# A change to a kernel

A Trainium2 kernel in Tile for eight cores. Each change is traced through the code before it is run; then its result is given, and at the end why.

## The inputs

From the reference program:

~~~python
kernel_name = 'mk_adaln_d1_jaxref_r4_cf851a'
_drawn_inputs = setup_float32
def setup_float32(seed: int=0):
    np.random.seed(seed)
    _w = jnp.asarray
    def _L0_attn_setup():
        import jax, jax.numpy as jnp
        import numpy as np
        B, SQ, H = (2, 512, 512)
        NH = 16
        HN = H // NH
        key = jax.random.key(0)
        ks = jax.random.split(key, 6)
        query = jax.random.normal(ks[0], (B, SQ, H), dtype=jnp.float32)
        k_in = jax.random.normal(ks[1], (B, SQ, H), dtype=jnp.float32)
        v_in = jax.random.normal(ks[2], (B, SQ, H), dtype=jnp.float32)
        Wqkv = jax.random.normal(ks[3], (3 * H, H), dtype=jnp.float32) * (1.0 / np.sqrt(H))
        Wproj = jax.random.normal(ks[4], (H, H), dtype=jnp.float32) * (1.0 / np.sqrt(H))
        bproj = jnp.zeros((H,), dtype=jnp.float32)
        return {'query': query, 'key': k_in, 'value': v_in, 'Wqkv': Wqkv, 'Wproj': Wproj, 'bproj': bproj}
    _L0_attn_in = _L0_attn_setup()
    def _L0_ffn_setup():
        import jax, jax.numpy as jnp
        import numpy as np
        B, S, D, H = (4, 512, 512, 2048)
        def fwht(x):
            orig_shape = x.shape
            n = orig_shape[-1]
            x = x.reshape(-1, n)
            h = 1
            while h < n:
                xb = x.reshape(-1, n // (2 * h), 2, h)
                a = xb[:, :, 0, :]
                b = xb[:, :, 1, :]
                x = jnp.stack([a + b, a - b], axis=2).reshape(-1, n)
                h *= 2
            scale = jnp.asarray(1.0 / np.sqrt(n), dtype=x.dtype)
            return (x * scale).reshape(orig_shape)
        key = jax.random.key(0)
        kx, k1, k2, k3 = jax.random.split(key, 4)
        x = jax.random.normal(kx, (B, S, D), dtype=jnp.float32)
        W1 = jax.random.normal(k1, (H, D), dtype=jnp.float32) * (1.0 / np.sqrt(D))
        W2 = jax.random.normal(k2, (D, H), dtype=jnp.float32) * (1.0 / np.sqrt(H))
        W3 = jax.random.normal(k3, (H, D), dtype=jnp.float32) * (1.0 / np.sqrt(D))
        return {'x': x, 'W1': W1, 'W2': W2, 'W3': W3}
    _L0_ffn_in = _L0_ffn_setup()
    _L0_c = _w((lambda *s: np.random.randn(*s).astype(np.float32) * 0.05)(2, 512))
    _L0_wmod = _w((lambda *s: np.random.randn(*s).astype(np.float32) * 0.05)(512, 6 * 512) * 512 ** (-0.5))
    _d = {'L0_attn_query': _L0_attn_in['query'], 'L0_attn_key': _L0_attn_in['key'], 'L0_attn_value': _L0_attn_in['value'], 'L0_attn_Wqkv': _L0_attn_in['Wqkv'], 'L0_attn_Wproj': _L0_attn_in['Wproj'], 'L0_attn_bproj': _L0_attn_in['bproj'], 'L0_ffn_W1': _L0_ffn_in['W1'], 'L0_ffn_W2': _L0_ffn_in['W2'], 'L0_ffn_W3': _L0_ffn_in['W3'], 'L0_c': _L0_c, 'L0_wmod': _L0_wmod}
    _x0 = _d['L0_attn_query']
    _d['L0_attn_query'] = jax.random.normal(jax.random.fold_in(jax.random.key(0), 1), (2, 2048, 512), dtype=_x0.dtype)
    del _x0
    return _d
def setup_float32(seed=0):
    import zlib
    import numpy as np
    out = dict(_drawn_inputs(seed))
    spreads = {'L0_attn_bproj': (0.0, 1.191)}
    factors = {'L0_attn_Wqkv': 3.951, 'L0_attn_Wproj': 3.93}
    for name, (base, spread) in spreads.items():
        noise = np.random.default_rng([zlib.crc32(name.encode()), seed]).standard_normal(out[name].shape)
        drawn = base * np.exp(spread * noise) if base else spread * noise
        out[name] = jnp.asarray(drawn.astype(out[name].dtype))
    for name, factor in factors.items():
        out[name] = (out[name] * factor).astype(out[name].dtype)
    return out
def setup_inputs():
    return {k: jnp.asarray(v).astype(jnp.bfloat16) for k, v in setup_float32(0).items()}
~~~

## The kernel

This version passes the check below.

~~~python
import contextlib
import numpy as np
import ml_dtypes
import concourse.bass as bass
import concourse.tile as tile
from concourse import mybir
BF = mybir.dt.bfloat16
F32 = mybir.dt.float32
AF = mybir.ActivationFunctionType
ALU = mybir.AluOpType
ET = mybir.EngineType
GROUPS = [list(range(8))]
NORM = 1.0 / float(np.sqrt(32.0))
SHIFT = 62.0
EPS = 1e-5
PIECES = [(0, 64), (512, 64), (1024, 64), (1536, 32), (1792, 32)]
PIECE_OF = [0, 0, 1, 1, 2, 2, 3, 4]
LAST_QC = (1, 3, 5, 6, 7)
def input_shard_spec():
    eight = ("core_a", "core_b", "hbm")
    return {
        "L0_ffn_W1": (eight, None),
        "L0_ffn_W3": (eight, None),
        "L0_ffn_W2": (eight, None),
        "L0_attn_Wproj": (eight, None),
    }
def _hadamard(n):
    h = np.ones((1, 1), np.float32)
    while h.shape[0] < n:
        h = np.block([[h, h], [h, -h]])
    return h
def kernel(tc, ins, outs):
    nc = tc.nc
    out = outs[0]
    x = ins["L0_attn_query"]
    xf = x[:, :, :].rearrange("b t d -> (b t) d")
    wqkv = ins["L0_attn_Wqkv"]
    wmod = ins["L0_wmod"]
    cin = ins["L0_c"]
    ident_d = nc.inline_tensor(np.eye(128, dtype=np.float32).astype(ml_dtypes.bfloat16), "ident_const")
    had_d = nc.inline_tensor(_hadamard(128).astype(ml_dtypes.bfloat16), "had_const")
    pid = nc.partition_id()
    b_own = pid // 4
    half = (pid // 2) % 2
    par = pid % 2
    with contextlib.ExitStack() as st:
        const = st.enter_context(tc.sbuf_pool(name="const", bufs=1))
        work = st.enter_context(tc.sbuf_pool(name="work", bufs=2))
        ppool = st.enter_context(tc.sbuf_pool(name="ppool", bufs=2))
        psum = st.enter_context(tc.psum_pool(name="psum", bufs=1))
        pv = {}
        spool = [None, None]
        rot = [["MA", "MB"], 0]
        held = [None]
        def open_phase(name, banks):
            if spool[0] is not None:
                spool[1].close()
            spool[1] = contextlib.ExitStack()
            spool[0] = spool[1].enter_context(tc.psum_pool(name=name, bufs=1))
            rot[0] = banks
            rot[1] = 0
        slow = {}
        last = [None]
        now = [0]
        pending = {}
        def mtile(shape, dtype, name):
            banks = rot[0]
            order = [banks[(rot[1] + i) % len(banks)] for i in range(len(banks))]
            order = [t for t in order if t != held[0]]
            tag = next((t for t in order if slow.get(t, 0) <= now[0]), order[0])
            rot[1] = banks.index(tag) + 1
            last[0] = tag
            slow.pop(tag, None)
            if tag in pending:
                pending.pop(tag)()
            return (psum if tag in ("MA", "MB") else spool[0]).tile(shape, dtype, name=name, tag=tag)
        def hold():
            held[0] = last[0]
        def release():
            held[0] = None
        st.callback(lambda: spool[1].close())
        open_phase("psA", ["MA", "MC"])
        xb = [const.tile([128, 8, 512], BF, name=f"xb{i}", tag="og", bufs=2) for i in range(2)]
        wm = [const.tile([128, 4, 512], BF, name=f"wm{i}", tag="fw", bufs=2) for i in range(2)]
        wmr = const.tile([128, 4, 256], BF, name="wmr")
        call = const.tile([12, 128], BF, name="call")
        ident = const.tile([128, 128], BF, name="ident")
        had = const.tile([128, 128], BF, name="had")
        bp = const.tile([1, 512], BF, name="bp")
        xr = const.tile([128, 5, 512], BF, name="xr")
        def load_x(eng, n0, n):
            eng.dma_start(
                out=xb[n0 // 8][:, n0 % 8 : n0 % 8 + n, :],
                in_=xf[bass.ds(b_own * 2048 + 128 * n0, 128 * n), :].rearrange("(n p) d -> p n d", p=128),
            )
        load_x(nc.sync, 0, 2)
        load_x(nc.scalar, 2, 2)
        nc.gpsimd.dma_start(out=call[0:4, :], in_=cin[bass.ds(b_own, 1), :].rearrange("b (k p) -> (b k) p", p=128))
        nc.gpsimd.dma_start(out=call[4:12, :], in_=cin[:, :].rearrange("b (k p) -> (b k) p", p=128))
        nc.gpsimd.dma_start(out=ident[:], in_=ident_d[:, :])
        for i in range(2):
            nc.scalar.dma_start(
                out=wm[i][:], in_=wmod[:, 512 * i : 512 * i + 512].rearrange("(k p) n -> p k n", p=128)
            )
        WT = const.tile([128, 4, 4, 96], BF, name="WT")
        base = (half * 8 + par) * 96
        for i in range(4):
            nc.sync.dma_start_transpose(out=WT[:, :, i, :], in_=wqkv[bass.ds(base + 192 * i, 96), :])
        load_x(nc.sync, 4, 4)
        load_x(nc.sync, 8, 4)
        load_x(nc.sync, 12, 4)
        mhalf = const.tile([128, 4], F32, name="mhalf")
        nc.vector.memset(mhalf[:], -0.5)
        Vaug = const.tile([128, 16, 4, 33], BF, name="Vaug")
        nc.vector.memset(Vaug[:, :, :, 32:33], 1.0)
        ones = const.tile([1, 128], BF, name="ones")
        nc.vector.memset(ones[:], 1.0)
        warm = const.tile([128, 512], BF, name="warm")
        nc.vector.memset(warm[:], 0.0)
        hT = const.tile([128, 4, 2048], BF, name="hT")
        mv = const.tile([128, 16, 2], F32, name="mv")
        KT = const.tile([128, 2048], BF, name="KT")
        QT = const.tile([128, 2048], BF, name="QT")
        WR = const.tile([128, 4, 3, 128], BF, name="WR")
        sT = const.tile([128, 12], BF, name="sT")
        msc = const.tile([128, 8], F32, name="msc")
        def pe_warm(n):
            wt = psum.tile([128, 512], F32, name="wt", tag="PV")
            for _ in range(n):
                nc.tensor.matmul(wt[:], warm[:, 0:128], warm[:], start=True, stop=True)
        xns = {}
        def ln_chunk(j):
            xc = xb[j // 2][:, 4 * (j % 2) : 4 * (j % 2) + 4, :]
            xn = work.tile([128, 4, 512], BF, name="xn")
            stt = work.tile([128, 4, 6], F32, name="stt")
            ve = work.tile([128, 4], F32, name="ve")
            rs = work.tile([128, 4], F32, name="rs")
            for t in range(4):
                nc.vector.bn_stats(stt[:, t, :], xc[:, t, :])
                nc.vector.bn_aggr(mv[:, 4 * j + t, :], stt[:, t, :])
                yield
            nc.vector.tensor_scalar(ve[:], mv[:, 4 * j : 4 * j + 4, 1], EPS, None, op0=ALU.add)
            nc.gpsimd.tensor_tensor(rs[:], ve[:], mhalf[:], ALU.pow)
            yield
            for t in range(4):
                n = 4 * j + t
                nc.vector.tensor_scalar(
                    xn[:, t, :], xc[:, t, :], mv[:, n, 0:1], rs[:, t : t + 1], op0=ALU.subtract, op1=ALU.mult
                )
                if t % 2:
                    yield
            xns[j] = xn
        def h_chunk(j, engs):
            xn = xns.pop(j)
            for c2 in range(2):
                T = mtile([128, 2, 512], BF, "T")
                for c in range(2):
                    ch = 2 * c2 + c
                    for t in range(4):
                        nc.tensor.transpose(
                            T[:, c, 128 * t : 128 * t + 128], xn[:, t, 128 * ch : 128 * ch + 128], ident[:]
                        )
                    if c == 0:
                        hold()
                        yield ("c", 512)
                release()
                for c in range(2):
                    ch = 2 * c2 + c
                    o = hT[:, ch, 512 * j : 512 * j + 512]
                    if engs[ch] == "a":
                        nc.scalar.activation(
                            out=o, in_=T[:, c, :], func=AF.Identity, scale=msc[:, 4 + ch : 5 + ch], bias=msc[:, ch : ch + 1]
                        )
                    else:
                        nc.vector.tensor_scalar(
                            o, T[:, c, :], msc[:, 4 + ch : 5 + ch], msc[:, ch : ch + 1], op0=ALU.mult, op1=ALU.add
                        )
                yield ("c", 512)
        def mod_own():
            th = const.tile([12, 128], F32, name="th")
            nc.scalar.activation(out=th[:], in_=call[:], func=AF.Tanh, scale=0.5)
            sl = const.tile([12, 128], F32, name="sl")
            slb = const.tile([12, 128], BF, name="slb")
            nc.vector.scalar_tensor_tensor(sl[:], th[:], 1.0, call[:], op0=ALU.add, op1=ALU.mult)
            nc.vector.tensor_scalar(slb[:], sl[:], 0.5, None, op0=ALU.mult)
            yield
            ps_c = mtile([128, 12], BF, "ps_c")
            nc.tensor.transpose(ps_c[:], slb[:], ident[0:12, 0:12])
            nc.vector.tensor_copy(sT[:], ps_c[:])
            yield
            ps_m = mtile([128, 8], F32, "ps_m")
            for m in range(8):
                for k in range(4):
                    nc.tensor.matmul(
                        ps_m[:, m : m + 1],
                        wm[m // 4][:, k, 128 * (m % 4) : 128 * (m % 4) + 128],
                        sT[:, k : k + 1],
                        start=(k == 0),
                        stop=(k == 3),
                    )
            nc.vector.tensor_copy(msc[:, 0:4], ps_m[:, 0:4])
            nc.vector.tensor_scalar(msc[:, 4:8], ps_m[:, 4:8], 1.0, None, op0=ALU.add)
        def reorder_w():
            for t, eng in ((1, nc.scalar), (0, nc.gpsimd), (2, nc.scalar)):
                o = WR[:, :, t, :].rearrange("p c (i d) -> p c i d", i=4)
                i = WT[:, :, :, 32 * t : 32 * t + 32]
                if eng is nc.scalar:
                    eng.copy(o, i)
                else:
                    eng.tensor_copy(o, i)
        W13s = const.tile([128, 2, 4, 256], BF, name="W13s")
        W2s = const.tile([128, 16, 64], BF, name="W2s")
        Wps = const.tile([128, 4, 64], BF, name="Wps")
        W13 = const.tile([128, 8, 2, 4, 256], BF, name="W13")
        W2g = const.tile([128, 8, 16, 64], BF, name="W2g")
        PM = const.tile([128, 8, 512], BF, name="PM")
        pms = const.tile([128, 512], BF, name="pms")
        ga = const.tile([128, 512], F32, name="ga")
        gb = const.tile([128, 512], F32, name="gb")
        cb1 = const.tile([128, 512], F32, name="cb1")
        sb = const.tile([128, 512], F32, name="sb")
        def broadcast(dst, src, pattern="R p f -> S p R f", stream=None):
            with tc.collective(replica_groups=GROUPS, shared_outs=[dst], sems=1, stream=stream) as cc:
                inc = cc.remote_dma_broadcast_einops(dst, src, remote_sem=cc.sems[0], repeat=pattern)
                cc.wait_inc(cc.sems[0], inc, acquire=[dst])
        def weights_load():
            nc.sync.dma_start_transpose(out=W2s[:], in_=ins["L0_ffn_W2"][:, :])
            nc.sync.dma_start_transpose(out=Wps[:], in_=ins["L0_attn_Wproj"][:, :])
            nc.sync.dma_start_transpose(out=W13s[:, 0], in_=ins["L0_ffn_W1"][:, :])
            nc.sync.dma_start_transpose(out=W13s[:, 1], in_=ins["L0_ffn_W3"][:, :])
            nc.sync.dma_start(out=had[:], in_=had_d[:, :])
            nc.sync.dma_start(
                out=wmr[:], in_=wmod[:, bass.ds(pid * 256 + 1024, 256)].rearrange("(k p) n -> p k n", p=128)
            )
            nc.sync.dma_start(out=bp[:], in_=ins["L0_attn_bproj"][:].unsqueeze(0))
            for p, (q0, T) in enumerate(PIECES):
                for b in range(2):
                    nc.sync.dma_start(out=xr[64 * b : 64 * b + T, p, :], in_=x[b, bass.ds(pid * T + q0, T), :])
        W2h = const.tile([128, 16, 64], BF, name="W2h")
        had16 = [None]
        def weights_gp():
            srep = const.tile([128, 4, 2, 64], BF, name="srep")
            cur = W2s
            for s in range(4):
                h = 1 << s
                nxt = const.tile([128, 16, 64], BF if s == 3 else F32, name=f"fw{s}", tag="fw", bufs=2)
                cv = cur[:].rearrange("p (a two h) d -> p a two h d", two=2, h=h)
                nv = nxt[:].rearrange("p (a two h) d -> p a two h d", two=2, h=h)
                nc.gpsimd.tensor_tensor(nv[:, :, 0], cv[:, :, 0], cv[:, :, 1], ALU.add)
                yield
                nc.gpsimd.tensor_tensor(nv[:, :, 1], cv[:, :, 0], cv[:, :, 1], ALU.subtract)
                yield
                cur = nxt
            had16[0] = (srep, cur)
            for k in range(4):
                nc.gpsimd.tensor_copy(srep[:, k, 0, :], sT[:, 4 + k : 5 + k].to_broadcast([128, 64]))
                nc.gpsimd.tensor_copy(srep[:, k, 1, :], sT[:, 8 + k : 9 + k].to_broadcast([128, 64]))
            nc.gpsimd.tensor_copy(pms[:, 0:256], Wps[:].rearrange("p a b -> p (a b)"))
            yield
        def weights_pe():
            srep, cur = had16[0]
            ps_r = mtile([128, 256], F32, "ps_r")
            for k in range(4):
                nc.tensor.matmul(ps_r[:], srep[:, k, :, :], wmr[:, k, :], start=(k == 0), stop=(k == 3))
            nc.vector.tensor_copy(pms[:, 256:512], ps_r[:])
            yield ("c", 1024)
            for hh in range(2):
                ps_h = mtile([128, 8, 64], F32, "ps_h")
                nc.tensor.matmul(ps_h[:], had[:], cur[:, 8 * hh : 8 * hh + 8, :], start=True, stop=True)
                nc.vector.tensor_copy(W2h[:, 8 * hh : 8 * hh + 8, :], ps_h[:])
                yield ("c", 512)
            broadcast(PM[:], pms[:])
            broadcast(
                W13[:].rearrange("p r a b c -> p r (a b c)"), W13s[:].rearrange("p a b c -> p (a b c)")
            )
            broadcast(W2g[:].rearrange("p r a b -> p r (a b)"), W2h[:].rearrange("p a b -> p (a b)"))
        def weights_post():
            mods = PM[:, :, 256:512].rearrange("p (m h) f -> p m h f", h=2)
            def guard(dst, m):
                sg = work.tile([128, 512], F32, name="sg", tag="tA")
                d = dst[:].rearrange("p (h f) -> p h f", h=2)
                s_ = sg[:].rearrange("p (h f) -> p h f", h=2)
                nc.vector.tensor_scalar(s_, mods[:, m], 0.0, 0.5, op0=ALU.is_ge, op1=ALU.subtract)
                nc.vector.scalar_tensor_tensor(d, mods[:, m], -1.0, mods[:, m], op0=ALU.mult, op1=ALU.max)
                nc.vector.scalar_tensor_tensor(d, d, 0.25, s_, op0=ALU.max, op1=ALU.mult)
            guard(ga, 0)
            guard(gb, 3)
            nc.gpsimd.tensor_copy(sb[:].rearrange("p (h f) -> p h f", h=2), mods[:, 1])
            nc.gpsimd.tensor_scalar(
                cb1[:].rearrange("p (h f) -> p h f", h=2), mods[:, 2], 1.0, None, op0=ALU.add
            )
        def proj_t(t, j, dst):
            for ch in range(4):
                nc.tensor.matmul(
                    dst, WR[:, ch, t, :], hT[:, ch, 512 * j : 512 * j + 512], start=(ch == 0), stop=(ch == 3)
                )
        def k_chunk(j, dst, eng=None):
            proj_t(1, j, dst)
            if eng == "a":
                nc.scalar.copy(KT[:, 512 * j : 512 * j + 512], dst)
            else:
                nc.vector.tensor_copy(KT[:, 512 * j : 512 * j + 512], dst)
        def q_chunk(j, dst, eng=None):
            proj_t(0, j, dst)
            nc.vector.tensor_copy(QT[:, 512 * j : 512 * j + 512], dst)
        def v_chunk(j, dst, eng=None):
            for t in range(4):
                n = 4 * j + t
                for ch in range(4):
                    nc.tensor.matmul(
                        dst[:, 128 * t : 128 * t + 128],
                        hT[:, ch, 128 * n : 128 * n + 128],
                        WR[:, ch, 2, :],
                        start=(ch == 0),
                        stop=(ch == 3),
                    )
            o = Vaug[:, 4 * j : 4 * j + 4, :, 0:32]
            i = dst.rearrange("p (t h d) -> p t h d", t=4, h=4)
            if eng == "a":
                nc.scalar.copy(o, i)
            else:
                nc.vector.tensor_copy(o, i)
        hids = {T: const.tile([128, 16, 2, 64], BF, name=f"hid{T}") for T in (64, 32)}
        units = [
            (qc, ktp, h) for j in range(4) for qc in range(2) for ktp in (2 * j, 2 * j + 1) for h in range(4)
        ]
        units += [(qc, ktp, h) for qc in range(2, 8) for ktp in range(8) for h in range(4)]
        NA = 32
        groups = [units[2 * i : 2 * i + 2] for i in range(NA)]
        i = 2 * NA
        while i < len(units):
            n = 3 if len(groups) % 2 == 0 else 2
            groups.append(units[i : i + n])
            i += n
        rstat = const.tile([128, 2, 8], F32, name="rstat")
        nc.vector.memset(rstat[:], 1.0)
        send = [const.tile([128, 8, 64], BF, name=f"send{J}") for J in range(5)]
        recv = [const.tile([128, 8, 64], BF, name=f"recv{J}") for J in range(5)]
        P_tiles = {}
        def emit_qk(g):
            us = groups[g]
            tag = f"S{g % 2}"
            S = spool[0].tile([128, len(us), 512], F32, name=tag, tag=tag)
            for kk in range(2):
                for u, (qc, ktp, h) in enumerate(us):
                    kt = 2 * ktp + kk
                    nc.tensor.matmul(
                        S[:, u, 256 * kk : 256 * kk + 256],
                        KT[32 * h : 32 * h + 32, 128 * kt : 128 * kt + 128],
                        QT[32 * h : 32 * h + 32, 256 * qc : 256 * qc + 256],
                        start=True,
                        stop=True,
                    )
            P = ppool.tile([128, len(us), 512], BF, name=f"P{g % 2}")
            nc.scalar.activation(out=P[:], in_=S[:], func=AF.Exp, scale=NORM, bias=-SHIFT)
            P_tiles[g] = P
        def emit_pv(g, between):
            P = P_tiles.pop(g)
            done = []
            for u, (qc, ktp, h) in enumerate(groups[g]):
                if ktp == 0 and h == 0:
                    if qc > 1:
                        between()
                    pv[qc] = psum.tile([128, 2, 4, 33], F32, name="PV", tag="MB" if qc == 1 else "PV")
                for kk in range(2):
                    for qb in range(2):
                        kt = 2 * ktp + kk
                        nc.tensor.matmul(
                            pv[qc][:, qb, h, :],
                            P[:, u, 256 * kk + 128 * qb : 256 * kk + 128 * qb + 128],
                            Vaug[:, kt, h, :],
                            start=(kt == 0 and h == 0 and qb == 0),
                            stop=(kt == 15 and h == 3 and qb == 1),
                            skip_group_check=True,
                        )
                if ktp == 7 and h == 3:
                    finish_pv(qc)
                    done.append(qc)
            return done
        norm_ctx = {}
        def finish_pv(qc):
            p = pv.pop(qc)
            rl = work.tile([128, 8], F32, name="rl")
            nc.vector.reciprocal(rl[:], p[:, :, :, 32].rearrange("p a b -> p (a b)"))
            ctx = work.tile([128, 2, 4, 32], BF, name="ctx")
            nc.vector.tensor_tensor(
                ctx[:].rearrange("p a b d -> p (a b) d"),
                p[:, :, :, 0:32].rearrange("p a b d -> p (a b) d"),
                rl[:].unsqueeze(2).to_broadcast([128, 8, 32]),
                ALU.mult,
            )
            nc.vector.tensor_tensor(rstat[:, 0, :], rstat[:, 0, :], rl[:], ALU.max)
            nc.vector.tensor_tensor(rstat[:, 1, :], rstat[:, 1, :], rl[:], ALU.min)
            norm_ctx[qc] = ctx
        def finish_qc(qc):
            ctx = norm_ctx.pop(qc)
            pt = mtile([128, 256], BF, "pt")
            for qb in range(2):
                nc.tensor.transpose(
                    pt[:, 128 * qb : 128 * qb + 128], ctx[:, qb].rearrange("p h d -> p (h d)"), ident[:]
                )
            p = PIECE_OF[qc]
            if PIECES[p][1] == 64:
                o, i = send[p][:, 4 * (qc % 2) : 4 * (qc % 2) + 4, :], pt[:].rearrange("p (s t) -> p s t", s=4)
            else:
                o, i = send[p][:, :, 0:32], pt[:].rearrange("p (s t) -> p s t", s=8)
            nc.vector.tensor_copy(o, i)
            if qc in LAST_QC:
                with tc.collective(replica_groups=GROUPS, shared_outs=[recv[p][:]], sems=1) as cc:
                    inc = cc.remote_dma_broadcast_einops(
                        recv[p][:], send[p][:], remote_sem=cc.sems[0], rearrange="R p S f -> S p R f"
                    )
                    cc.wait_inc(cc.sems[0], inc, acquire=[recv[p][:]])
        x2s, h2s = {}, {}
        def ffn_a(J):
            m0 = mtile([128, 512], F32, "m0")
            for ch in range(4):
                nc.tensor.matmul(
                    m0[:],
                    recv[J][:, 2 * ch : 2 * ch + 2, :],
                    PM[:, :, 64 * ch : 64 * ch + 64],
                    start=(ch == 0),
                    stop=False,
                )
                hold()
                yield ("c", 512)
            release()
            nc.tensor.matmul(m0[:], ones[:], bp[:], start=False, stop=True)
            t0 = work.tile([128, 512], F32, name="t0", tag="tA")
            x2 = work.tile([128, 512], F32, name="x2", bufs=3)
            nc.vector.tensor_tensor(t0[:], m0[:], ga[:], ALU.mult)
            nc.vector.scalar_tensor_tensor(x2[:], t0[:], 2.0, xr[:, J, :], op0=ALU.mult, op1=ALU.add)
            s6 = work.tile([128, 6], F32, name="s6")
            m2 = work.tile([128, 2], F32, name="m2")
            nc.vector.bn_stats(s6[:], x2[:])
            nc.vector.bn_aggr(m2[:], s6[:])
            v2 = work.tile([128, 1], F32, name="v2")
            r2 = work.tile([128, 1], F32, name="r2")
            nc.vector.tensor_scalar(v2[:], m2[:, 1:2], EPS, None, op0=ALU.add)
            nc.gpsimd.tensor_tensor(r2[:], v2[:], mhalf[:, 0:1], ALU.pow)
            t1 = work.tile([128, 512], F32, name="t1", tag="tA")
            h2 = work.tile([128, 512], BF, name="h2", bufs=3)
            nc.vector.scalar_tensor_tensor(t1[:], x2[:], m2[:, 0:1], cb1[:], op0=ALU.subtract, op1=ALU.mult)
            nc.vector.scalar_tensor_tensor(h2[:], t1[:], r2[:], sb[:], op0=ALU.mult, op1=ALU.add)
            x2s[J], h2s[J] = x2, h2
            yield ("c", 512)
        def ffn_b(J, slot):
            yield ("until", slot)
            x2, h2 = x2s.pop(J), h2s.pop(J)
            T = PIECES[J][1]
            mt = mtile([128, 4, 2, 64], BF, "mt")
            for ch in range(4):
                nc.tensor.transpose(
                    mt[:, ch].rearrange("p b t -> p (b t)"), h2[:, 128 * ch : 128 * ch + 128], ident[:]
                )
            h2T = work.tile([128, 4, 2 * T], BF, name="h2T", tag=f"h2T{T}", bufs=1)
            nc.vector.tensor_copy(h2T[:].rearrange("p c (b t) -> p c b t", b=2), mt[:, :, :, 0:T])
            yield ("wait", 1)
            hid = hids[T]
            for i in range(4):
                for w in range(2):
                    dst = mtile([128, 4, 2 * T], F32, ("mg", "mu")[w])
                    hold()
                    for q in range(4):
                        for ch in range(4):
                            nc.tensor.matmul(
                                dst[:, q, :],
                                W13[:, 2 * i + q // 2, w, ch, 128 * (q % 2) : 128 * (q % 2) + 128],
                                h2T[:, ch, :],
                                start=(ch == 0),
                                stop=(ch == 3),
                            )
                        if w == 1 and q == 1:
                            if mtag in pending:
                                pending.pop(mtag)()
                        if q < 3:
                            yield ("c", 8 * T)
                    if w == 0:
                        slow[held[0]] = now[0] + 2
                        last_tag = held[0]
                    release()
                    if w == 0:
                        tt = work.tile([128, 4, 2 * T], F32, name="tt", tag="tt", bufs=2)
                        uu = work.tile([128, 4, 2 * T], F32, name="uu", tag="uu", bufs=2)
                        nc.scalar.activation(out=tt[:], in_=dst[:], func=AF.Tanh, scale=0.5)
                        mtag = last_tag
                        def gate(uu=uu, tt=tt, mg=dst):
                            nc.vector.scalar_tensor_tensor(uu[:], tt[:], 1.0, mg[:], op0=ALU.add, op1=ALU.mult)
                        pending[mtag] = gate
                    else:
                        nc.vector.tensor_tensor(
                            hid[:, 4 * i : 4 * i + 4, :, 0:T],
                            uu[:].rearrange("p q (b t) -> p q b t", b=2),
                            dst[:].rearrange("p q (b t) -> p q b t", b=2),
                            ALU.mult,
                        )
                    yield ("c", 8 * T)
            yield ("wait", 1)
            mo = mtile([128, 512], F32, "mo")
            hold()
            for o in range(16):
                nc.tensor.matmul(
                    mo[:],
                    hid[:, o].rearrange("p b t -> p (b t)"),
                    W2g[:, :, o, :],
                    start=(o == 0),
                    stop=(o == 15),
                )
                if o < 15:
                    yield ("c", 512)
            release()
            t2 = work.tile([128, 512], F32, name="t2", tag="tA")
            ob = work.tile([128, 512], BF, name="ob")
            nc.vector.tensor_tensor(t2[:], mo[:], gb[:], ALU.mult)
            nc.vector.scalar_tensor_tensor(
                ob[:], t2[:], 1.0 / float(np.sqrt(2048.0)), x2[:], op0=ALU.mult, op1=ALU.add
            )
            g_ = const.tile([128, 8, 512], BF, name="og", tag="og", bufs=2)
            q0 = PIECES[J][0]
            if T == 64:
                broadcast(g_[:], ob[:], stream="out")
            else:
                for b in range(2):
                    broadcast(g_[64 * b : 64 * b + T], ob[64 * b : 64 * b + T], stream="out")
            for b in range(2):
                nc.sync.dma_start(
                    out=out[b, q0 : q0 + 8 * T, :].rearrange("(R t) d -> t R d", R=8),
                    in_=g_[64 * b : 64 * b + T, :, :],
                )
            yield ("c", 512)
        def chunk(j):
            yield from h_chunk(j, "vvvv")
            yield ("wait", 1)
            dst = mtile([128, 512], F32, "mk")
            k_chunk(j, dst[:])
            yield ("c", 2048)
            dst = mtile([128, 512], F32, "mv")
            v_chunk(j, dst[:])
            yield ("c", 2048)
        def q_filler(j):
            q_chunk(j, mtile([128, 512], F32, "mq")[:])
            yield ("c", 2048)
        with tc.manual_schedule(engines={ET.PE, ET.Activation, ET.DVE, ET.Pool}):
            fillers = []
            events = []
            credit = [0.0]
            blocked = [0]
            def dummy(cols):
                w_ = mtile([128, 512], F32, "wd")
                while cols > 0:
                    nc.tensor.matmul(w_[:], warm[:, 0:128], warm[:], start=True, stop=True)
                    cols -= 512
            def fill(slot, budget, floor=0):
                got = 0
                credit[0] = min(credit[0] + budget, budget)
                while fillers and credit[0] > 0 and slot >= blocked[0]:
                    try:
                        kind, v = next(fillers[0])
                    except StopIteration:
                        fillers.pop(0)
                        continue
                    if kind == "wait":
                        blocked[0] = slot + v
                    elif kind == "until":
                        blocked[0] = v
                    else:
                        credit[0] -= v
                        got += v
                if got + 256 <= floor:
                    dummy(floor - got)
            def start_ffn(p):
                blocked[0] = 0
                fillers.insert(0, ffn_a(p))
                fillers.append(ffn_b(p, now[0] + 6))
            def drain(gen):
                for _ in gen:
                    pass
            def weave(gen, other):
                for v in gen:
                    for o in other:
                        next(o, None)
                    yield v
                drain(other[0])
            mo_ = mod_own()
            l0 = ln_chunk(0)
            for t in (send[3], send[4], hids[32]):
                nc.vector.memset(t[:], 0.0)
            nc.vector.memset(xr[:, 3:5, :], 0.0)
            for _ in range(3):
                next(l0)
            next(mo_)
            next(l0)
            next(l0)
            pe_warm(30)
            next(mo_)
            drain(l0)
            drain(mo_)
            reorder_w()
            l1 = ln_chunk(1)
            for i, _ in enumerate(h_chunk(0, "avav")):
                if i % 2:
                    pe_warm(3 * i - 1)
                    next(l1, None)
                    next(l1, None)
            S0 = spool[0].tile([128, 2, 512], F32, name="S0", tag="S0")
            S1 = spool[0].tile([128, 2, 512], F32, name="S1", tag="S1")
            k_chunk(0, mtile([128, 512], F32, "mk")[:], "a")
            q_chunk(0, S0[:, 0, :])
            v_chunk(0, S1[:, 0, :], "a")
            weights_load()
            drain(l1)
            wg = weights_gp()
            LAG = 2
            cur = None
            for g in range(len(groups) + LAG):
                now[0] = g
                if g < len(groups):
                    if g == NA + 2:
                        weights_post()
                    if g == NA:
                        open_phase("psB", ["MA", "MB"])
                    if g < NA and g % 8 == 0:
                        if cur is not None:
                            for f in fillers:
                                drain(f)
                            fillers.clear()
                        j = g // 8 + 1
                        if j < 3:
                            cur = weave(chunk(j), [ln_chunk(j + 1), wg])
                            fillers.append(cur)
                        elif j == 3:
                            drain(wg)
                            cur = chunk(j)
                            fillers.append(cur)
                        else:
                            cur = None
                            fillers.append(weights_pe())
                            fillers.append(q_filler(1))
                    emit_qk(g)
                filled = []
                def between():
                    filled.append(1)
                    fill(now[0], 1100, 512)
                if g >= LAG:
                    for qc in emit_pv(g - LAG, between):
                        events.append((g + 2, finish_qc, qc))
                        if qc in LAST_QC:
                            events.append((g + 5, start_ffn, PIECE_OF[qc]))
                        if qc in (2, 4):
                            fillers.insert(0, q_filler(qc // 2 + 1))
                for e in [e for e in events if e[0] <= g]:
                    events.remove(e)
                    e[1](e[2])
                if g >= 2 and not filled:
                    fill(g, 1000 if g < NA else 1100, 0 if g < NA else 512)
            open_phase("psC", ["MA", "MB", "X0", "X1", "X2", "X3", "X4"])
            assert [e[1] for e in sorted(events, key=lambda e: e[0])] == [finish_qc, start_ffn]
            finish_qc(7)
            rest = [f for f in fillers]
            work_left = (v for f in rest for v in f)
            got = 0
            for kind, v in work_left:
                got += v if kind == "c" else 0
                if got > 6000:
                    break
            for _ in ffn_a(4):
                pass
            for _ in work_left:
                pass
            for kind, v in ffn_b(4, 0):
                if kind == "wait":
                    dummy(512 * 2)
~~~

## The check

Each version is built for the chip and then run in the instruction-level simulator with its race detector on. The run must end, and the outputs must be finite and agree with the reference within bounds. A version can fail by a data race, a semaphore race, a deadlock, NaN or inf, wrong values, a read of memory that it has not written, or a refusal by the build. The simulator fills memory that was never written with NaN and refuses most reads of bytes that still belong to an earlier tile. Tile gives a tile its slot at its first write; tiles of one tag take their slots in the order in which the code first writes them, while other ready work may be reordered; a deadlock over slots is found when the kernel is built.

## Change 1, to the kernel above

~~~diff
--- before.py
+++ after.py
@@ -257,6 +257,10 @@
                 nc.gpsimd.tensor_copy(srep[:, k, 1, :], sT[:, 8 + k : 9 + k].to_broadcast([128, 64]))
             nc.gpsimd.tensor_copy(pms[:, 0:256], Wps[:].rearrange("p a b -> p (a b)"))
             yield
+        def weights_w13():
+            broadcast(
+                W13[:].rearrange("p r a b c -> p r (a b c)"), W13s[:].rearrange("p a b c -> p (a b c)")
+            )
         def weights_pe():
             srep, cur = had16[0]
             ps_r = mtile([128, 256], F32, "ps_r")
@@ -270,9 +274,6 @@
                 nc.vector.tensor_copy(W2h[:, 8 * hh : 8 * hh + 8, :], ps_h[:])
                 yield ("c", 512)
             broadcast(PM[:], pms[:])
-            broadcast(
-                W13[:].rearrange("p r a b c -> p r (a b c)"), W13s[:].rearrange("p a b c -> p (a b c)")
-            )
             broadcast(W2g[:].rearrange("p r a b -> p r (a b)"), W2h[:].rearrange("p a b -> p (a b)"))
         def weights_post():
             mods = PM[:, :, 256:512].rearrange("p (m h) f -> p m h f", h=2)
@@ -332,15 +333,17 @@
             n = 3 if len(groups) % 2 == 0 else 2
             groups.append(units[i : i + n])
             i += n
+        NG = len(groups)
         rstat = const.tile([128, 2, 8], F32, name="rstat")
         nc.vector.memset(rstat[:], 1.0)
         send = [const.tile([128, 8, 64], BF, name=f"send{J}") for J in range(5)]
         recv = [const.tile([128, 8, 64], BF, name=f"recv{J}") for J in range(5)]
         P_tiles = {}
+        fillers = []
+        events = []
         def emit_qk(g):
             us = groups[g]
-            tag = f"S{g % 2}"
-            S = spool[0].tile([128, len(us), 512], F32, name=tag, tag=tag)
+            S = spool[0].tile([128, len(us), 512], F32, name="S", tag=f"S{g % 2}")
             for kk in range(2):
                 for u, (qc, ktp, h) in enumerate(us):
                     kt = 2 * ktp + kk
@@ -351,15 +354,14 @@
                         start=True,
                         stop=True,
                     )
-            P = ppool.tile([128, len(us), 512], BF, name=f"P{g % 2}")
+            P = ppool.tile([128, len(us), 512], BF, name="P", tag=f"P{g % 2}")
             nc.scalar.activation(out=P[:], in_=S[:], func=AF.Exp, scale=NORM, bias=-SHIFT)
             P_tiles[g] = P
-        def emit_pv(g, between):
+        def emit_pv(g, between=None):
             P = P_tiles.pop(g)
-            done = []
             for u, (qc, ktp, h) in enumerate(groups[g]):
                 if ktp == 0 and h == 0:
-                    if qc > 1:
+                    if between is not None:
                         between()
                     pv[qc] = psum.tile([128, 2, 4, 33], F32, name="PV", tag="MB" if qc == 1 else "PV")
                 for kk in range(2):
@@ -375,8 +377,15 @@
                         )
                 if ktp == 7 and h == 3:
                     finish_pv(qc)
-                    done.append(qc)
-            return done
+                    events.append((now[0] + 2, finish_qc, qc))
+                    if qc in LAST_QC:
+                        events.append((now[0] + 5, start_ffn, PIECE_OF[qc]))
+                    if qc in (2, 4):
+                        fillers.insert(0, q_filler(qc // 2 + 1))
+        def start_ffn(p):
+            blocked[0] = 0
+            fillers.insert(0, ffn_a(p))
+            fillers.append(ffn_b(p, now[0] + 8))
         norm_ctx = {}
         def finish_pv(qc):
             p = pv.pop(qc)
@@ -412,7 +421,10 @@
                     )
                     cc.wait_inc(cc.sems[0], inc, acquire=[recv[p][:]])
         x2s, h2s = {}, {}
+        sides = []
         def ffn_a(J):
+            t0 = work.tile([128, 512], F32, name="t0", tag="tA")
+            x2 = work.tile([128, 512], F32, name="x2", bufs=3)
             m0 = mtile([128, 512], F32, "m0")
             for ch in range(4):
                 nc.tensor.matmul(
@@ -422,13 +434,11 @@
                     start=(ch == 0),
                     stop=False,
                 )
-                hold()
-                yield ("c", 512)
-            release()
             nc.tensor.matmul(m0[:], ones[:], bp[:], start=False, stop=True)
-            t0 = work.tile([128, 512], F32, name="t0", tag="tA")
-            x2 = work.tile([128, 512], F32, name="x2", bufs=3)
             nc.vector.tensor_tensor(t0[:], m0[:], ga[:], ALU.mult)
+            yield ("c", 2560)
+            sides.append(ln2(J, t0, x2))
+        def ln2(J, t0, x2):
             nc.vector.scalar_tensor_tensor(x2[:], t0[:], 2.0, xr[:, J, :], op0=ALU.mult, op1=ALU.add)
             s6 = work.tile([128, 6], F32, name="s6")
             m2 = work.tile([128, 2], F32, name="m2")
@@ -438,12 +448,13 @@
             r2 = work.tile([128, 1], F32, name="r2")
             nc.vector.tensor_scalar(v2[:], m2[:, 1:2], EPS, None, op0=ALU.add)
             nc.gpsimd.tensor_tensor(r2[:], v2[:], mhalf[:, 0:1], ALU.pow)
+            yield
             t1 = work.tile([128, 512], F32, name="t1", tag="tA")
             h2 = work.tile([128, 512], BF, name="h2", bufs=3)
             nc.vector.scalar_tensor_tensor(t1[:], x2[:], m2[:, 0:1], cb1[:], op0=ALU.subtract, op1=ALU.mult)
             nc.vector.scalar_tensor_tensor(h2[:], t1[:], r2[:], sb[:], op0=ALU.mult, op1=ALU.add)
             x2s[J], h2s[J] = x2, h2
-            yield ("c", 512)
+            yield
         def ffn_b(J, slot):
             yield ("until", slot)
             x2, h2 = x2s.pop(J), h2s.pop(J)
@@ -457,45 +468,46 @@
             nc.vector.tensor_copy(h2T[:].rearrange("p c (b t) -> p c b t", b=2), mt[:, :, :, 0:T])
             yield ("wait", 1)
             hid = hids[T]
-            for i in range(4):
+            nq = 4
+            for i in range(16 // nq):
                 for w in range(2):
-                    dst = mtile([128, 4, 2 * T], F32, ("mg", "mu")[w])
+                    dst = mtile([128, nq, 2 * T], F32, ("mg", "mu")[w])
                     hold()
-                    for q in range(4):
+                    for q in range(nq):
+                        o = nq * i + q
                         for ch in range(4):
                             nc.tensor.matmul(
                                 dst[:, q, :],
-                                W13[:, 2 * i + q // 2, w, ch, 128 * (q % 2) : 128 * (q % 2) + 128],
+                                W13[:, o // 2, w, ch, 128 * (o % 2) : 128 * (o % 2) + 128],
                                 h2T[:, ch, :],
                                 start=(ch == 0),
                                 stop=(ch == 3),
                             )
-                        if w == 1 and q == 1:
-                            if mtag in pending:
-                                pending.pop(mtag)()
-                        if q < 3:
+                        if w == 1 and q == nq // 2 - 1 and mtag in pending:
+                            pending.pop(mtag)()
+                        if q < nq - 1:
                             yield ("c", 8 * T)
                     if w == 0:
-                        slow[held[0]] = now[0] + 2
-                        last_tag = held[0]
-                    release()
-                    if w == 0:
-                        tt = work.tile([128, 4, 2 * T], F32, name="tt", tag="tt", bufs=2)
-                        uu = work.tile([128, 4, 2 * T], F32, name="uu", tag="uu", bufs=2)
+                        mtag = held[0]
+                        slow[mtag] = now[0] + 2
+                        tt = work.tile([128, nq, 2 * T], F32, name="tt", tag="tt", bufs=2)
+                        uu = work.tile([128, nq, 2 * T], F32, name="uu", tag="uu", bufs=2)
                         nc.scalar.activation(out=tt[:], in_=dst[:], func=AF.Tanh, scale=0.5)
-                        mtag = last_tag
                         def gate(uu=uu, tt=tt, mg=dst):
                             nc.vector.scalar_tensor_tensor(uu[:], tt[:], 1.0, mg[:], op0=ALU.add, op1=ALU.mult)
                         pending[mtag] = gate
                     else:
                         nc.vector.tensor_tensor(
-                            hid[:, 4 * i : 4 * i + 4, :, 0:T],
+                            hid[:, nq * i : nq * i + nq, :, 0:T],
                             uu[:].rearrange("p q (b t) -> p q b t", b=2),
                             dst[:].rearrange("p q (b t) -> p q b t", b=2),
                             ALU.mult,
                         )
+                    release()
                     yield ("c", 8 * T)
             yield ("wait", 1)
+            t2 = work.tile([128, 512], F32, name="t2", tag="tA")
+            ob = work.tile([128, 512], BF, name="ob")
             mo = mtile([128, 512], F32, "mo")
             hold()
             for o in range(16):
@@ -509,8 +521,6 @@
                 if o < 15:
                     yield ("c", 512)
             release()
-            t2 = work.tile([128, 512], F32, name="t2", tag="tA")
-            ob = work.tile([128, 512], BF, name="ob")
             nc.vector.tensor_tensor(t2[:], mo[:], gb[:], ALU.mult)
             nc.vector.scalar_tensor_tensor(
                 ob[:], t2[:], 1.0 / float(np.sqrt(2048.0)), x2[:], op0=ALU.mult, op1=ALU.add
@@ -520,8 +530,14 @@
             if T == 64:
                 broadcast(g_[:], ob[:], stream="out")
             else:
-                for b in range(2):
-                    broadcast(g_[64 * b : 64 * b + T], ob[64 * b : 64 * b + T], stream="out")
+                with tc.collective(replica_groups=GROUPS, shared_outs=[g_[:]], sems=1, stream="out") as cc:
+                    inc = 0
+                    for b in range(2):
+                        r = slice(64 * b, 64 * b + T)
+                        inc += cc.remote_dma_broadcast_einops(
+                            g_[r], ob[r], remote_sem=cc.sems[0], repeat="R p f -> S p R f"
+                        )
+                    cc.wait_inc(cc.sems[0], inc, acquire=[g_[:]])
             for b in range(2):
                 nc.sync.dma_start(
                     out=out[b, q0 : q0 + 8 * T, :].rearrange("(R t) d -> t R d", R=8),
@@ -541,8 +557,6 @@
             q_chunk(j, mtile([128, 512], F32, "mq")[:])
             yield ("c", 2048)
         with tc.manual_schedule(engines={ET.PE, ET.Activation, ET.DVE, ET.Pool}):
-            fillers = []
-            events = []
             credit = [0.0]
             blocked = [0]
             def dummy(cols):
@@ -552,6 +566,9 @@
                     cols -= 512
             def fill(slot, budget, floor=0):
                 got = 0
+                for sd in list(sides):
+                    if next(sd, 1) is not None:
+                        sides.remove(sd)
                 credit[0] = min(credit[0] + budget, budget)
                 while fillers and credit[0] > 0 and slot >= blocked[0]:
                     try:
@@ -566,12 +583,12 @@
                     else:
                         credit[0] -= v
                         got += v
-                if got + 256 <= floor:
+                if got + 128 <= floor:
                     dummy(floor - got)
-            def start_ffn(p):
-                blocked[0] = 0
-                fillers.insert(0, ffn_a(p))
-                fillers.append(ffn_b(p, now[0] + 6))
+            def run_events():
+                for e in sorted([e for e in events if e[0] <= now[0]], key=lambda e: e[0]):
+                    events.remove(e)
+                    e[1](e[2])
             def drain(gen):
                 for _ in gen:
                     pass
@@ -610,63 +627,72 @@
             weights_load()
             drain(l1)
             wg = weights_gp()
-            LAG = 2
             cur = None
-            for g in range(len(groups) + LAG):
+            for g in range(NA + 2):
                 now[0] = g
-                if g < len(groups):
-                    if g == NA + 2:
-                        weights_post()
-                    if g == NA:
-                        open_phase("psB", ["MA", "MB"])
-                    if g < NA and g % 8 == 0:
-                        if cur is not None:
-                            for f in fillers:
-                                drain(f)
-                            fillers.clear()
-                        j = g // 8 + 1
-                        if j < 3:
-                            cur = weave(chunk(j), [ln_chunk(j + 1), wg])
-                            fillers.append(cur)
-                        elif j == 3:
-                            drain(wg)
-                            cur = chunk(j)
-                            fillers.append(cur)
-                        else:
-                            cur = None
-                            fillers.append(weights_pe())
-                            fillers.append(q_filler(1))
+                if g < NA and g % 8 == 0:
+                    for f in fillers:
+                        drain(f)
+                    fillers.clear()
+                    j = g // 8 + 1
+                    if j < 3:
+                        fillers.append(weave(chunk(j), [ln_chunk(j + 1), wg]))
+                    elif j == 3:
+                        drain(wg)
+                        weights_w13()
+                        fillers.append(chunk(j))
+                    else:
+                        fillers.append(weights_pe())
+                        fillers.append(q_filler(1))
+                if g < NA:
+                    emit_qk(g)
+                if g >= 2:
+                    emit_pv(g - 2)
+                run_events()
+                if 2 <= g < NA:
+                    fill(g, 1000)
+            for f in fillers:
+                drain(f)
+            fillers.clear()
+            open_phase("psB", ["MA", "MB"])
+            for g in range(NA, NG + 2):
+                now[0] = g
+                if g == NA + 4:
+                    weights_post()
+                if g < NG:
                     emit_qk(g)
                 filled = []
                 def between():
                     filled.append(1)
-                    fill(now[0], 1100, 512)
-                if g >= LAG:
-                    for qc in emit_pv(g - LAG, between):
-                        events.append((g + 2, finish_qc, qc))
-                        if qc in LAST_QC:
-                            events.append((g + 5, start_ffn, PIECE_OF[qc]))
-                        if qc in (2, 4):
-                            fillers.insert(0, q_filler(qc // 2 + 1))
-                for e in [e for e in events if e[0] <= g]:
-                    events.remove(e)
-                    e[1](e[2])
-                if g >= 2 and not filled:
-                    fill(g, 1000 if g < NA else 1100, 0 if g < NA else 512)
+                    fill(g, 1100, 512)
+                if g >= NA + 2:
+                    emit_pv(g - 2, between)
+                run_events()
+                if not filled and g < NG + 1:
+                    fill(g, 1100, 512)
             open_phase("psC", ["MA", "MB", "X0", "X1", "X2", "X3", "X4"])
             assert [e[1] for e in sorted(events, key=lambda e: e[0])] == [finish_qc, start_ffn]
             finish_qc(7)
             rest = [f for f in fillers]
             work_left = (v for f in rest for v in f)
-            got = 0
-            for kind, v in work_left:
-                got += v if kind == "c" else 0
-                if got > 6000:
-                    break
-            for _ in ffn_a(4):
-                pass
-            for _ in work_left:
-                pass
+            def run_left(cols):
+                got = 0
+                for kind, v in work_left:
+                    now[0] += 3
+                    got += v if kind == "c" else 0
+                    if got > cols:
+                        break
+            for sd in sides:
+                drain(sd)
+            sides.clear()
+            run_left(6000)
+            drain(ffn_a(4))
+            run_left(512)
+            next(sides[0])
+            run_left(1536)
+            next(sides[0])
+            run_left(1e9)
             for kind, v in ffn_b(4, 0):
+                now[0] += 3
                 if kind == "wait":
                     dummy(512 * 2)
~~~

### Trace

1. Hunks, in order.
- `weights_w13` is a new function holding the W13 broadcast, removed from `weights_pe`.
- `NG`, `fillers`, `events` are defined earlier. P tiles get explicit tags P0/P1; S tiles keep their tags S0/S1 and take the name S.
- `emit_pv` takes `between=None` and pushes events itself; `start_ffn` moves up and its offset grows from 6 to 8.
- `ffn_a` no longer yields between matmuls. Its tail becomes generator `ln2`, queued in `sides`; tags tA, x2, h2.
- `ffn_b`: `nq = 4`, `mtag = held[0]`, later `release()`, t2 and ob declared before mo.
- T=32 output: one collective, one semaphore, two broadcasts into `g_`.
- `fill` steps `sides`; the dummy threshold is 128. The main loop is split at NA, and the tail is rewritten with `run_left`.

2. W13 broadcast. The call sits at `j == 3`, so g=16, after `drain(wg)`. W13s is written by the two transposes in `weights_load`, issued before the loop, so the read follows the write and Tile orders the two by data. Could the new place put remote writes next to crossbar transposes, which the Trainium skill's hang page lists as a hard DMA hang? Tile serialises transposes against remote-DMA sends, and no transpose is written after `weights_load`. How a peer's ready signal is placed is not printed. All cores still emit W13, PM, W2g in one identical order. W13's first reader is `ffn_b(0)` at g=46.

3. Names. `start_ffn` uses `blocked` and `ffn_b`; `emit_pv` uses `q_filler`. All are locals of `kernel` bound before the first call, so the closures resolve. S tags match the earlier `S0`/`S1`. psB still totals 3+2 banks for S plus MA, MB, PV = 8.

4. First loop, g=0..33. At g=0 `fillers` is empty and `chunk(1)` is appended; at g=8, 16, 24 the old fillers drain first. Group 8 holds units 16 and 17 (j=1, ktp=2), whose K columns come from chunk 1, drained at g=8. At g=24 `weights_pe` and `q_filler(1)` go in: about 4096 columns against eight fills of 1000, and the rest is drained before psB. `emit_qk(32)` reads QT columns 512 up for qc 2, written by `q_filler(1)` before it. That closes the read order.

5. Join at NA. Group 27 ends qc 0, so `finish_qc(0)` is due at 31; group 31 ends qc 1 at g=33, giving events 35 and 38. `now[0]` then returns to 32 and no event is skipped, since both lie ahead. `emit_pv(30)` and `(31)` run in loop one, and loop two starts pv at g=34 with group 32. Each group is popped once. The qc 1 accumulator in MB is finished before psB offers MB to `mtile`.

6. End of loop. 192 units after the first 64, five per two groups: 38 pairs make 190, and group 108 holds the last two. NG=109, the last g is 110, and `emit_pv(108)` pushes 112 and 115. The assert sees exactly `finish_qc, start_ffn`; qc 6 ended at g=97, with its start at 102.

7. Does `q_filler(2)` reach QT in time? qc 2 ends in group 44, so at g=46 it is inserted at the front. `ffn_b(0)` yields `until` 38+8=46, and 46>=46 is not blocked. qc 4's first unit is offset 64, group 57, so eleven slots remain. `q_filler(3)` goes in at 72 (`ffn_b(1)`'s until is also 72) and is needed at group 83.

8. Can `x2s.pop(J)` run before `ln2` stored it? For J=0: the start is at 38; `ffn_a` costs 2560 from credit 1100, giving -1460; then -360 at 39 and 740 at 40, when `next` appends `ln2`. Fills 41 and 42 step it, and `x2s[0]` is set at 42 against 46. For J=3, start 102, with credit perhaps 500 lower: appended by about 105, stored by about 107, before the tail. The `next(sd, 1) is not None` test removes it only on exhaustion, since both yields give None. Starts at 38, 64, 89 and 102 never clear a pending `until` of a neighbour early, as each gap exceeds 8.

9. Slots of tA (bufs=2). t0 is written in `ffn_a` and read in the first `ln2` step. Could two other tA writes come between? Only the t2 of one ending `ffn_b` fits before the next fill steps `sides`; the following `ffn_b` needs a whole body. So t0 plus t2 use two slots, and t1 comes after t0's read. Declaring t2 early takes no slot, because a slot is given at the first write. x2 (bufs=3): demand up to the end of `ffn_b(1)` is about 58400 columns from g=46, so it ends near 99; x2 of J=4 is written in the tail, when only J=2 and 3 are live.

10. PSUM holds. `ffn_a` drops `hold()` but emits all five matmuls and the read of m0 without a yield, so no other group enters its bank. `first_mm` of another group on that bank would clear bits per the Trainium skill's PSUM page; `mtile` skips `held[0]`, which `ffn_b` keeps across its yields. The old `release()` in `ffn_a` could drop `ffn_b`'s hold; that is now gone. `mtag = held[0]` is read before `release()`, and nothing else calls `hold()` in phase B. If `m0` takes the bank of a waiting gate, `pending.pop(tag)()` emits the gate first. At q=1 of w=1 any gate left is emitted before `uu` is read.

11. Indices. `o = nq * i + q`, `o // 2` = 2i + q//2 and `o % 2` = q % 2: identical to before. At i=3, q=3, o=15 gives W13[7], columns 128..255.

12. T=32 output. Two calls add their returned `inc` on one semaphore. Could the wait pass early? It asks for the sum, and no intermediate value is waited on, so only all increments meet it; the DMA page's hazard needs a partial threshold. `acquire=[g_[:]]` covers rows 32..63 and 96..127, which nobody writes, but the output DMA reads only `g_[64 * b : 64 * b + T]`. Whether the builder limits two broadcasts per collective is not printed.

13. Tail. `run_left` breaks from a `for`, yet `work_left` is still referenced, so the generator resumes. `sides` is drained and cleared, then `drain(ffn_a(4))` appends one `ln2`; `sides[0]` is that one, and two `next` calls store `x2s[4]` before `ffn_b(4, 0)`. `weights_post` at g=36 still precedes `ffn_a(0)` at 38.

14. Weighing: no step ends in a fault. The riskiest new access is the two-broadcast collective on `g_`, closed by waiting on the summed `inc`, with unwritten rows left unread; next is `x2s.pop`, closed by `until` at +8 against storage about four or five slots after the start. The forecast is a pass, with residual doubt on the collective's unprinted rules.

Verdict before the run: it passes the check (chance of passing: 83 in 100).

### Result

The version passed the check.

## Why change 1 passed

A near version deadlocked:

~~~text
concourse.bass_interp.DeadlockException: Deadlock detected!
Tile mq_2133 (needed by I-2134, InstMatmult from kernel.py::295) is waiting for a slot of tag 'MA' of pool 'psB' (bufs=1); all of that tag's slots are held by mo_1932.
If the tiles on a line above must be live at the same time, raise bufs= for their tag or give some of them another tag.
Core 0, ins I-2135, InstMatmult from kernel.py::295 deadlocked waiting for instruction I-2134, InstMatmult from kernel.py::295 to start in instruction I-2135
Core 0, ins I-2136, InstMatmult from kernel.py::295 deadlocked waiting for instruction I-2135, InstMatmult from kernel.py::295 to start in instruction I-2136
[cut]
~~~

From that version to this one:

~~~diff
--- before.py
+++ after.py
@@ -74,5 +74,5 @@
             if tag in pending:
                 pending.pop(tag)()
-            return spool[0].tile(shape, dtype, name=name, tag=tag)
+            return (psum if tag in ("MA", "MB") else spool[0]).tile(shape, dtype, name=name, tag=tag)
         def hold():
             held[0] = last[0]
@@ -364,6 +364,5 @@
                     if between is not None:
                         between()
-                    pool, tag = (spool[0], "PV1") if qc == 1 else (psum, "PV")
-                    pv[qc] = pool.tile([128, 2, 4, 33], F32, name="PV", tag=tag)
+                    pv[qc] = psum.tile([128, 2, 4, 33], F32, name="PV", tag="MB" if qc == 1 else "PV")
                 for kk in range(2):
                     for qb in range(2):
@@ -436,10 +435,7 @@
                     stop=False,
                 )
-                hold()
-                yield ("c", 512)
-            release()
             nc.tensor.matmul(m0[:], ones[:], bp[:], start=False, stop=True)
             nc.vector.tensor_tensor(t0[:], m0[:], ga[:], ALU.mult)
-            yield ("c", 512)
+            yield ("c", 2560)
             sides.append(ln2(J, t0, x2))
         def ln2(J, t0, x2):
~~~

The easiest place to break was the bank hold. While `mo` accumulates its 16 matmuls, `ffn_b` yields with `held[0]` set to its bank, and `start_ffn` can put `ffn_a` in front of it. In this version `ffn_a` emits its five matmuls and the read of `m0` without a yield and calls neither `hold()` nor `release()`, so `order = [t for t in order if t != held[0]]` keeps steering other tiles away from `mo`.

The near version kept `hold()`, `yield ("c", 512)` and `release()` in `ffn_a`. There is one variable `held`: `hold()` replaced `mo`'s bank with `m0`'s, and `release()` set None. The rotation then came back to `MA`. The message says `mq_2133` waits for `MA`, "held by mo_1932". PE follows the written order, so `mo`'s remaining matmuls stand behind `mq`, and the slot never frees. The rule comes from the code and the message.

The likely pair is `ffn_b(0)` and `q_filler(3)`, inserted at g=72 after `start_ffn` at 64. The passing kernel has the same lines; its earlier start (`now[0] + 6`) likely let `mo` finish first (not run). The other two hunks move pools and tags and do not cure this.

On a chip. No chip run of this version is shown, and a pass in the simulator leaves that open.

The trace in hindsight. The forecast was right. Step 10 decided it: "The old `release()` in `ffn_a` could drop `ffn_b`'s hold; that is now gone" is the near version's fault. One detail of step 2 is false: it puts W13's first read at g=46, but `q_filler(2)` spends that slot's credit and a `yield ("wait", 1)` follows the transposes of `ffn_b(0)`, so by count the read comes at 48; the order step 2 argues for is unchanged. The other recounts agree: NG=109, starts at 38, 64, 89 and 102, `x2s[0]` stored at 42 against 46, `q_filler(3)` inserted at 72.

Step 14 ranked the two-broadcast collective as riskiest, above the hold; the near run shows the hold is where it breaks. Steps 2 and 12 rested on unprinted rules: how ready signals are placed, and whether two broadcasts may share a collective. The pass shows only that the checker objected to neither. Step 8 allowed "perhaps 500 lower" credit, an estimate; the pass bears out its order.

To carry over. When generators interleaved on one in-order engine share a single hold variable, check that no generator which can run inside another's held span sets or clears it, and that a tile whose matmuls are still to be written keeps its bank out of the rotation.
